# A change to a kernel

A Trainium2 kernel in raw Bass. Each change is traced through the code before it is run; then its result is given, and at the end why.

## The inputs

From the reference program:

~~~python
kernel_name = 'mk_vit_tower_cls_d1_tok_img1024_r4_ad4f4f'
~~~

The reference program's inputs, by name, type and shape:

~~~text
x: float32 [32, 64, 256, 4]
cls_tok: float32 [1, 1, 256]
L0_tok_Wq_w: float32 [64, 64]
L0_tok_Wq_b: float32 [64]
L0_tok_Wk_w: float32 [64, 64]
L0_tok_Wk_b: float32 [64]
L0_tok_Wv_w: float32 [64, 64]
L0_tok_Wv_b: float32 [64]
L0_tok_w_bias: float32 [256, 256]
L0_tok_out_w: float32 [256, 256]
L0_tok_out_b: float32 [256]
L0_tok_ln_g: float32 [256]
L0_tok_ln_b: float32 [256]
L0_tok_local_mask: bool [256, 256]
L0_attn_basis_q: float32 [32, 256]
L0_attn_phase_q: float32 [256, 32]
L0_attn_amp_q: float32 [256, 32]
L0_attn_basis_k: float32 [32, 256]
L0_attn_phase_k: float32 [256, 32]
L0_attn_amp_k: float32 [256, 32]
L0_attn_basis_v: float32 [32, 256]
L0_attn_phase_v: float32 [256, 32]
L0_attn_amp_v: float32 [256, 32]
L0_attn_basis_o: float32 [32, 256]
L0_attn_phase_o: float32 [256, 32]
L0_attn_amp_o: float32 [256, 32]
L0_ffn_w12: float32 [8, 512, 256]
L0_ffn_w3: float32 [8, 256, 256]
L0_ffn_shared_w1: float32 [1024, 256]
L0_ffn_shared_w2: float32 [1024, 256]
L0_ffn_shared_w3: float32 [256, 1024]
L0_ffn_router_w: float32 [8, 256]
L0_ffn_expert_bias: float32 [8]
~~~

## The kernel

This version passes the check below. Parts that the changes do not touch are left out, as marked.

~~~python
from contextlib import ExitStack
import numpy as np
import concourse.bass as bass
from concourse import mybir
F32 = mybir.dt.float32
F32R = mybir.dt.float32r
U8 = mybir.dt.uint8
ALU = mybir.AluOpType
ACT = mybir.ActivationFunctionType
AX_X = mybir.AxisListType.X
B, C, L, H = 32, 64, 256, 4
D = C * H
P = 128
LT = L // P
FT = D // P
NH, HD, HARM = 16, 16, 32
SLOT = 32
# ... lines 18 to 21 left out
STACKED = 3 * HD
G2 = NH * SLOT2 // P
NP = L + 2
N = L + 1
CLS = L
# ... lines 27 to 35 left out
def build(nc, a, out):
    with ExitStack() as whole:
        def sem(name):
            return whole.enter_context(nc.semaphore(name))
# ... lines 40 to 42 left out
        eye = whole.enter_context(nc.sbuf_tensor("eye", [P, P], F32))
        mhalf = whole.enter_context(nc.sbuf_tensor("mhalf", [P, 2], F32))
        ps = whole.enter_context(nc.psum_tensor("ps", [P, 8, 512], F32))
        with ExitStack() as ctx:
            stage_a(nc, ctx, sem, a, hscr, mv3, rs3, eye, mhalf, ps)
        with ExitStack() as ctx:
            stage_b(nc, ctx, sem, a, out, hscr, mv3, rs3, eye, ps)
def stage_a(nc, ctx, sem, a, hscr, mv3, rs3, eye, mhalf, ps):
    def sb(name, shape, dt=F32):
        return ctx.enter_context(nc.sbuf_tensor(name, shape, dt))
# ... lines 53 to 56 left out
    def temp(*shape):
        at[0] += int(np.prod(shape))
        assert at[0] <= NH * LT * N
        names = "abc"[:len(shape)]
        return spare[:, at[0] - int(np.prod(shape)):at[0]].rearrange(
            "p (%s) -> p %s" % (" ".join(names), " ".join(names)), **dict(zip(names, shape)))
    wbT, mskf = temp(LT, L), temp(LT, L)
    phs, amp, tr, tn = temp(D), temp(D), temp(D), temp(D)
    bdf = temp(2, FT, P)
    bdm = temp(FT, P)
# ... lines 67 to 72 stand in the diff
    wqr = sb("wqr", [P, 2, 2, P], F32R)
    idr = sb("idr", [P, C], F32R)
    browr = sb("browr", [2 * SLOT, H * 2 * C + D], F32R)
# ... lines 76 to 82 left out
    basT = sb("basT", [P, FT, 3 * HARM])
    basoT = sb("basoT", [P, FT, 3 * HARM])
    W = sb("W", [P, D])
    Wz = sb("Wz", [3 * HARM, 3, D])
# ... lines 87 to 91 left out
    clsrs = sb("clsrs", [1, 1])
# ... lines 93 to 116 left out
    zT = sb("zT", [P, FT, N])
    rT = sb("rT", [3 * HARM, NP])
    qhi = [sb("qhi", [P, FT, NP], F32R)] * 2
    qlo = [sb("qlo", [P, FT, NP], F32R)] * 2
    khi = [sb("khi%d" % p, [P, FT, NP], F32R) for p in range(2)]
    klo = [sb("klo%d" % p, [P, FT, NP], F32R) for p in range(2)]
    q2 = [sb("q2_%d" % p, [P, G2, NP], F32R) for p in range(U)]
    km = [sb("km_%d" % p, [P, 2, G2, NP], F32R) for p in range(2)]
    bdh = sb("bdh", [P, 2, FT, P], F32R)
    bdl = sb("bdl", [P, 2, FT, P], F32R)
    negr = [sb("negr%d" % p, [P, NP], F32R) for p in range(2)]
    negc_ok = sem("negc_ok")
    negc = sb("negc", [NH, 1])
# ... lines 130 to 134 left out
    va = [sb("va%d" % p, [P, LT, NH, SLOT]) for p in range(2)]
    mx = sb("mx", [P, LT, NH])
    pcs = [sb("pcs%d" % p, [STACKED, NP], F32R) for p in range(2)]
    pce = sb("pce", [NH, NP])
    pcl = sb("pcl", [NH, NP], F32R)
    pcr = [sb("pcr%d" % p, [NH, N]) for p in range(2)]
# ... lines 141 to 146 left out
    (c_load, c_set, d_step, half_ok, mask_ok, wb_ok, ew_ok, arg_ok, cos_ok, w_ok, clsvar_ok, clsrs_ok, clsz_ok, clsT_ps,
     clsT_ok, clsr_ps, clsr_ok, clsqkv_ps, spread_ok) = (
        sem(x) for x in ("c_load", "c_set", "d_step", "half_ok", "mask_ok", "wb_ok", "ew_ok", "arg_ok", "cos_ok", "w_ok",
                         "clsvar_ok", "clsrs_ok", "clsz_ok", "clsT_ps", "clsT_ok", "clsr_ps", "clsr_ok", "clsqkv_ps",
                         "spread_ok"))
    x_in, h2_out, cls_in = sem("x_in"), sem("h2_out"), sem("cls_in")
    xround_ok, xsp_ok, mixw_ok = sem("xround_ok"), sem("xsp_ok"), sem("mixw_ok")
    q_ps, kv_ps, ek_ok, tq_ok, ekv_ok, sum_ps = (sem(x) for x in ("q_ps", "kv_ps", "ek_ok", "tq_ok", "ekv_ok", "sum_ps"))
    y_step, y_ok, h_ps, ln1, hn_ok, h_st, ln2, z_ok, zt_ps, zt_ok = (
        sem(x) for x in ("y_step", "y_ok", "h_ps", "ln1", "hn_ok", "h_st", "ln2", "z_ok", "zt_ps", "zt_ok"))
    p1, p2, hg_ok = sem("p1"), sem("p2"), sem("hg_ok")
    root1, root2 = sem("root1"), sem("root2")
    pce_ok, pch_ok, pcl_ok, pcs_in = sem("pce_ok"), sem("pch_ok"), sem("pcl_ok"), sem("pcs_in")
    wo_in, wos_ok, vb_ok, vb_in, roh_ok = sem("wo_in"), sem("wos_ok"), sem("vb_ok"), sem("vb_in"), sem("roh_ok")
    r_ps, r_ok, qk_ps, v_ps, v_ok, hi_ok, lo_ok = (
        sem(x) for x in ("r_ps", "r_ok", "qk_ps", "v_ps", "v_ok", "hi_ok", "lo_ok"))
    ones_in, km_set = sem("ones_in"), sem("km_set")
# ... lines 164 to 169 stand in the diff
        sem(x) for x in ("s_ps", "s_ok", "pv_ps", "og_ok", "ot_ps", "rc_ok", "on_ok", "onT_ps", "onT_ok",
                         "ro_ps", "ro_ok", "o_ps", "h2_ok", "ln3", "clso_ok"))
    loads = [(wkv, a["wkv"]), (wq, a["wq"]), (idn, a["idn"]), (brow, a["brow"]), (bq, a["bq"]), (wbT, a["wbT"]), (mskT, a["mskT"]),
             (outw, a["outw"]), (lng, a["lng"]), (lnb, a["lnb"]), (basT, a["basT"]), (basoT, a["basoT"]),
             (phs, a["phs"]), (amp, a["amp"]), (bdm, a["bdm"]),
             (vbdm, a["vbdm"]), (eye, a["eye"]), (clsr, a["clsr"])]
    LOADED = 16 * len(loads)
    def bank(n, w=512):
        return ps[:, n, 0:w]
    def later(i):
# ... lines 180 to 188 stand in the diff
    PLACES = (((0, 1), (2,)), ((0, 2), (1,)))
    MAXROW = SLOT2 + STACKED
    HALF = G2 // FT
    QAT = [FT * (g % HALF) + g // HALF for g in range(G2)]
    def has(i):
        return not isinstance(i, int) or 0 <= i < B
# ... lines 195 to 204 left out
    def _(sp):
        for k in range(2):
            sp.dma_start(xs[k * C:(k + 1) * C, :],
# ... lines 208 to 213 stand in the diff
            for k in range(2):
                sp.dma_start(t[MAXROW + k:MAXROW + k + 1, k, :, :].bitcast(F32),
                             oner[0:24, 0:G2 * NP // 24].bitcast(F32)).then_inc(ones_in, 16)
        sp.wait_ge(w_ok, 1)
        for k in range(3):
            sp.dma_start(wo3[k * HARM:(k + 1) * HARM, :], W[3 * HARM:P, :]).then_inc(wo_in, 16)
        sp.wait_ge(vb_ok, 2)
        for place, part in ((0, vbh), (1, vbh), (2, vbd)):
            sp.dma_start(vbds[HD * place:HD * (place + 1), :, :].bitcast(F32), part.bitcast(F32)).then_inc(vb_in, 16)
        sp.dma_start(hscr[B], h2[:]).then_inc(h2_out, 16)
        def spread_q(j, p):
            sp.wait_ge(lo_ok, 2 * j + 2)
            for part, places in zip((qhi, qlo), PLACES[0]):
                for place in places:
                    for k in range(2):
                        row = SLOT2 * k + HD * place
                        sp.dma_start(q2[p % U][row:row + HD, :, :].rearrange("d (j w) l -> d j (w l)", w=FT).bitcast(F32),
                                     part[p % 2][SLOT2 * k:SLOT2 * (k + 1), :, :].rearrange("p w l -> p (w l)").bitcast(F32)
                                     ).then_inc(q_in, 16)
        def spread_k(j, p, f):
            if not isinstance(j, int) or j >= 2:
                sp.wait_ge(s_ps, SN * (j - 2) + SN // FT * (f + 1))
            for part, places in zip((khi, klo), PLACES[1]):
                for place in places:
                    for k in range(2):
                        row = SLOT2 * k + HD * place
# ... lines 240 to 253 stand in the diff
                sp.wait_ge(h2_ok, b)
# ... lines 255 to 270 stand in the diff
        sp.wait_ge(h2_ok, B + 1)
        sp.dma_start(hscr[B], h2[:]).then_inc(h2_out, 16)
        sp.wait_ge(h2_out, 16 * (B + 2))
    @block.tensor
# ... lines 275 to 282 stand in the diff
                        last = pe.matmul(ps[:, 2, f * L:(f + 1) * L], wqr[:, term, hh, :], xh[p % 2][:, 2 * f + hh, :],
                                         start=(hh == 0 and term == 0), stop=(hh == 1 and term == 1))
            last.then_inc(q_ps, 1)
        def mixer_kv(j, p, t):
            if t == 1:
                pe.wait_ge(tq_ok, j + 1)
            pe.matmul(ps[:, 3 - t, :], oner[:], browr[:, 0:H * 2 * C], start=True, stop=False, skip_group_check=True)
            for h in range(H):
                for term in range(2):
                    last = pe.matmul(ps[:, 3 - t, h * 2 * C:(h + 1) * 2 * C], xh[p % 2][:, h, t * P:(t + 1) * P],
                                     wkvr[:, term, :], start=False, stop=(h == H - 1 and term == 1),
                                     skip_group_check=True)
            last.then_inc(kv_ps, 1)
        def mixer_sum(j, n):
            pe.wait_ge(ek_ok, 2 * j + 2)
            pe.wait_ge(ekv_ok, 2 * j + 1 + n)
            for f in range(FT):
                for s in range(LT):
                    last = pe.matmul(ps[:, 3 - n, f * L:(f + 1) * L], (ek, ekv)[n][:, s, f * P:(f + 1) * P],
                                     ewT[:, s, :], start=(s == 0), stop=(s == LT - 1))
            last.then_inc(sum_ps, 1)
        def mixer_out(j, p, t):
            if t == 0:
                pe.wait_ge(y_ok, j + 1)
            o = ps[:, 3, t * D:(t + 1) * D]
            pe.matmul(o, oner[:], browr[:, H * 2 * C:], start=True, stop=False, skip_group_check=True)
            for h in range(H):
                pe.matmul(o[:, h * C:(h + 1) * C], xh[p % 2][:, h, t * P:(t + 1) * P], idr[:], start=False, stop=False,
                          skip_group_check=True)
            for f in range(FT):
                last = pe.matmul(o, rden[:, f, t * P:(t + 1) * P], outw[:, f, :], start=False, stop=(f == FT - 1),
                                 skip_group_check=True)
            if t == LT - 1:
# ... lines 316 to 353 stand in the diff
                pe.wait_ge(q_in, 16 * DMAS * (m + 1))
# ... lines 355 to 367 stand in the diff
        def scores(b, p, n):
            g, t, k = n // (2 * LT), n // 2 % LT, n % 2
            if n == 0:
                pe.wait_ge(negm_in, 32 * b + 32)
            if k == 0 and (n > 0 or later(b)):
                pe.wait_ge(s_ok, b * PAIRS + n // 2)
            pe.matmul(ps[:, 4 + k, 0:NP], km[p % 2][0:MAXROW + 2, k, g, t * P:(t + 1) * P], q2[p % U][0:MAXROW + 2, QAT[g], :],
                      start=True, stop=True).then_inc(s_ps, 1)
        def values(b, p, g):
            pe.wait_ge(s_ok, b * PAIRS + LT * HPG // 2 * (g + 1))
            if g == 0:
                if later(b):
                    pe.wait_ge(h2_ok, b)
                pe.wait_ge(pcs_in, 32 * b + 32)
                pe.wait_ge(v_ok, b + 1)
# ... lines 383 to 416 left out
        pe.wait_ge(c_load, LOADED)
# ... lines 418 to 432 left out
        pe.matmul(ps[0:NH, 3, 0:D], rbc[:], Wz[:, 2, :], start=True,
                  stop=True).then_inc(clsqkv_ps, 1)
        def step(b, p):
            for n in range(NH):
                todo = list(range(mx_upto[n], mx_upto[n + 1])) if has(b + 1) else []
                if todo:
                    maxima(b + 1, p + 1, todo[0])
# ... lines 440 to 456 stand in the diff
                        out_resonances(b - 1)
                    if n == 5:
                        attend_out(b - 1)
# ... lines 460 to 487 stand in the diff
        pe.wait_ge(ones_in, 16 * 2 * 2)
        pe.wait_ge(vb_in, 16 * 3)
# ... lines 490 to 492 left out
        for g in range(G):
            last = pe.transpose(ps[0:B, 3, g * P:(g + 1) * P], clso[:, g, :], eye[:])
# ... lines 495 to 507 left out
    def _(act):
        def mixer_gate(j):
            act.wait_ge(q_ps, j + 1)
            act.activation(tq[:].rearrange("p f l -> p (f l)"), bank(2), ACT.Tanh, bias=bqh[:], scale=0.5).then_inc(tq_ok, 1)
        def mixer_exp(j, t):
            act.wait_ge(kv_ps, 2 * j + t + 1)
            kv = bank(3 - t).rearrange("p (h w) -> p h w", h=H)
# ... lines 515 to 526 stand in the diff
            act.activation(pT[:, 2 * g:2 * g + 2, t, :], ps[:, 4:6, 0:N], ACT.Exp, scale=HD ** -0.5).then_inc(s_ok, 1)
        def take_group(b, g):
# ... lines 529 to 531 left out
            act.activation(og[:, g, :], ps[:, 7, 0:N], ACT.Copy).then_inc(og_ok, 1)
        def mixer_norm(b, p):
            act.wait_ge(p1, b + 1)
            if not isinstance(b, int) or b >= U:
                act.wait_ge(h2_ok, b - U + 1)
            for t in range(LT):
                act.activation(hres[p % U][:, t, :], ps[:, 3, t * D:(t + 1) * D], ACT.Identity, bias=nb[:, t:t + 1],
                               scale=rs[:, t:t + 1]).then_inc(hn_ok, 1)
        def attn_norm(b, p):
            act.wait_ge(p2, b + 1)
            for t in range(LT):
# ... lines 543 to 561 stand in the diff
                    if n == 4:
                        act.wait_ge(ro_ps, b)
# ... lines 564 to 597 stand in the diff
        act.activation(ewT[:], wbT[:], ACT.Exp).then_inc(ew_ok, 1)
        act.wait_ge(clsT_ps, 1)
        act.activation(zT[:, :, CLS:N], ps[:, 6, 0:FT].rearrange("p (f o) -> p f o", o=1), ACT.Copy).then_inc(clsT_ok, 1)
        act.wait_ge(clsr_ps, 1)
        act.activation(rT[:, CLS:NP], ps[0:3 * HARM, 5, 16:17].broadcast_to([3 * HARM, 2]), ACT.Copy).then_inc(clsr_ok, 1)
        steps_of(act, step)
        act.wait_ge(onT_ps, B + 1)
        act.activation(onT[:, :, 0:B], ps[:, 5, 0:FT * B].rearrange("p (f b) -> p f b", f=FT), ACT.Copy).then_inc(onT_ok, 1)
        act.wait_ge(ro_ps, B + 1)
        act.activation(ro[:, 0:B], ps[0:3 * HARM, 6, 0:B], ACT.Copy).then_inc(roh_ok, 1)
    @block.vector
    def _(dve):
        def mixer_ekv(j, t):
            dve.wait_ge(ek_ok, 2 * j + t + 1)
            kv = bank(3 - t).rearrange("p (h w) -> p h w", h=H)
            dve.tensor_tensor(ekv[:, t, :].rearrange("p (h w) -> p h w", h=H), kv[:, :, C:2 * C],
                              ek[:, t, :].rearrange("p (h w) -> p h w", h=H), ALU.mult).then_inc(ekv_ok, 1)
        def mixer_inverse(j, f):
            if f == 0:
                dve.wait_ge(sum_ps, 2 * j + 1)
            dve.reciprocal(rden[:, f, :], ps[:, 3, f * L:(f + 1) * L]).then_inc(y_step, 1)
        def mixer_y(j):
            dve.wait_ge(sum_ps, 2 * j + 2)
            dve.wait_ge(tq_ok, j + 1)
            flat = lambda t: t[:].rearrange("p f l -> p (f l)")
            dve.scalar_tensor_tensor(out=flat(tq), in0=flat(tq), scalar=1.0, in1=bank(2), op0=ALU.add,
                                     op1=ALU.mult).then_inc(y_step, 1)
            dve.wait_ge(y_step, 3 * j + 3)
            dve.scalar_tensor_tensor(out=flat(rden), in0=flat(tq), scalar=0.5, in1=flat(rden), op0=ALU.mult,
                                     op1=ALU.mult).then_inc(y_ok, 1)
        def mixer_stats(b):
            dve.wait_ge(h_ps, b + 1)
            for t in range(LT):
                dve.bn_stats(st[:, t, :], ps[:, 3, t * D:(t + 1) * D]).then_inc(ln1, 1)
            dve.wait_ge(ln1, b * 5 + 2)
            dve.memset(tick[:], 0.0)
            for t in range(LT):
                dve.bn_aggr(mv[:, t, :], st[:, t, :]).then_inc(ln1, 1)
            dve.wait_ge(ln1, b * 5 + 4)
            dve.tensor_scalar(rs[:], mv[:, :, 1], EPS, None, ALU.add).then_inc(ln1, 1)
        def attn_stats(b, p):
            dve.wait_ge(h_st, b + 1)
            for t in range(LT):
                dve.bn_stats(st2[:, t, :], hres[p % U][:, t, :]).then_inc(ln2, 1)
            dve.wait_ge(ln2, b * 5 + 2)
            dve.memset(tick[:], 0.0)
            for t in range(LT):
                dve.bn_aggr(mv2[:, t, :], st2[:, t, :]).then_inc(ln2, 1)
            dve.wait_ge(ln2, b * 5 + 4)
            dve.tensor_scalar(rs2[:], mv2[:, :, 1], EPS, None, ALU.add).then_inc(ln2, 1)
        def out_low(b):
            dve.wait_ge(roh_ok, b + 1)
            dve.tensor_tensor(ro[HARM:2 * HARM, :], ps[HARM:2 * HARM, 7, 0:L], ro[HARM:2 * HARM, :], ALU.subtract).then_inc(ro_ok, 1)
# ... lines 651 to 668 stand in the diff
            dve.wait_ge(ot_ps, b * LT + t + 1)
            o = ps[:, 7, :].rearrange("p (h s) -> p h s", s=SLOT)
            dve.reciprocal(rc[:, t * NH:(t + 1) * NH], o[:, :, HD]).then_inc(rc_ok, 1)
            dve.wait_ge(rc_ok, b * LT + t + 1)
            dve.tensor_tensor(on[:, t, :].rearrange("p (h d) -> p h d", d=HD), o[:, :, 0:HD],
                              rc[:, t * NH:(t + 1) * NH].rearrange("p (x o) -> p x o", o=1).broadcast_to([P, NH, HD]),
                              ALU.mult).then_inc(on_ok, 1)
            if t == LT - 1:
                dve.tensor_copy(clso[:, :, bass.ds(b, 1)], og[:, :, CLS:N]).then_inc(clso_ok, 1)
        def residual(b, p):
# ... lines 679 to 681 left out
            dve.tensor_tensor(flat(h2), bank(7), flat(hres[p % U]), ALU.add).then_inc(h2_ok, 1)
        def ffn_stats(b):
# ... lines 684 to 690 left out
            dve.wait_ge(ln3, b * 5 + 4)
            dve.tensor_copy(mv3[:, bass.ds(b * LT, LT), :].rearrange("p t m -> p (t m)"),
# ... lines 693 to 727 stand in the diff
        dve.memset(mhalf[:], -0.5).then_inc(half_ok, 1)
        dve.memset(clso[:], 0.0).then_inc(clso_ok, 1)
        dve.memset(Wz[:], 0.0)
        dve.memset(one1[:], 1.0)
        for t in negr:
# ... lines 733 to 740 left out
        dve.memset(va[1][:], 0.0).then_inc(d_step, 1)
        dve.wait_ge(d_step, 1)
        dve.memset(va[0][:, :, :, HD:HD + 1], 1.0)
        dve.memset(va[1][:, :, :, HD:HD + 1], 1.0).then_inc(c_set, 1)
        dve.wait_ge(c_load, LOADED)
        steps = [1]
        def chain(ins):
            steps[0] += 1
            ins.then_inc(d_step, 1)
            dve.wait_ge(d_step, steps[0])
        dve.tensor_copy(mskf[:], mskT[:]).then_inc(mask_ok, 1)
        chain(dve.tensor_scalar(tn[:], phs[:], 1.0 / (2 * np.pi), ROUND, ALU.mult, ALU.add))
        chain(dve.tensor_scalar(tr[:], tn[:], ROUND, None, ALU.subtract))
        chain(dve.scalar_tensor_tensor(out=tn[:], in0=tr[:], scalar=-TWO_PI_1, in1=phs[:], op0=ALU.mult, op1=ALU.add))
        chain(dve.scalar_tensor_tensor(out=W[:], in0=tr[:], scalar=-TWO_PI_2, in1=tn[:], op0=ALU.mult, op1=ALU.add))
        chain(dve.scalar_tensor_tensor(out=tn[:], in0=tr[:], scalar=-TWO_PI_3, in1=W[:], op0=ALU.mult, op1=ALU.add))
        chain(dve.scalar_tensor_tensor(out=W[:], in0=tn[:], scalar=-1.0, in1=tn[:], op0=ALU.mult, op1=ALU.max))
        dve.tensor_scalar(tn[:], W[:], -1.0, float(np.pi / 2), ALU.mult, ALU.add).then_inc(arg_ok, 1)
        chain(dve.bn_stats(clsst[:], clsr[:]))
        chain(dve.bn_aggr(clsmv[:], clsst[:]))
        dve.tensor_scalar(clsrs[:], clsmv[:, 1:2], EPS, None, ALU.add).then_inc(clsvar_ok, 1)
        dve.wait_ge(clsrs_ok, 1)
        dve.tensor_scalar(clsz[:], clsr[:], clsmv[:, 0:1], clsrs[:], ALU.subtract, ALU.mult).then_inc(clsz_ok, 1)
# ... lines 764 to 770 left out
        dve.tensor_copy(Wz[2 * HARM:3 * HARM, 2, :], W[2 * HARM:3 * HARM, :]).then_inc(w_ok, 1)
# ... lines 772 to 775 left out
        dve.tensor_scalar(bqh[:], bq[:], 0.5, None, ALU.mult)
        chain(dve.tensor_copy(browr[:], brow[0:2 * SLOT, :]))
        dve.tensor_tensor(wkvr[:, 1, :], wkv[:, 1, :], wkvr[:, 1, :], ALU.subtract)
        dve.tensor_tensor(wqr[:, 1, :, :], wq[:, 1, :, :], wqr[:, 1, :, :], ALU.subtract)
        dve.tensor_tensor(browr[SLOT:2 * SLOT, :], brow[SLOT:2 * SLOT, :], browr[SLOT:2 * SLOT, :],
                          ALU.subtract).then_inc(mixw_ok, 1)
# ... lines 782 to 787 stand in the diff
        chain(last)
        chain(dve.tensor_copy(bdh[:], bdf[:]))
        dve.tensor_tensor(bdl[:].rearrange("p a f h -> p (a f h)"), bdf[:].rearrange("p a f h -> p (a f h)"),
                          bdh[:].rearrange("p a f h -> p (a f h)"), ALU.subtract)
        dve.tensor_copy(vbd[:, :, HD], vbdm[:].rearrange("p (h d) -> p h d", d=HD)[:, :, 0])
        chain(dve.tensor_tensor(vbd[:, :, 0:HD], ps[0:NH, 3, 0:D].rearrange("p (h d) -> p h d", d=HD),
                                vbdm[:].rearrange("p (h d) -> p h d", d=HD), ALU.mult))
        dve.tensor_copy(vbh[:], vbd[:]).then_inc(vb_ok, 1)
        dve.wait_ge(vb_ok, 1)
        dve.tensor_tensor(vbd[:].bitcast(F32R), vbd[:], vbh[:], ALU.subtract).then_inc(vb_ok, 1)
        dve.wait_ge(wo_in, 16 * 3)
        chain(dve.tensor_copy(wos[:], wo3[0:3 * HARM, :]))
        dve.tensor_tensor(wos[2 * HARM:3 * HARM, :], wo3[2 * HARM:3 * HARM, :], wos[2 * HARM:3 * HARM, :],
                          ALU.subtract).then_inc(wos_ok, 1)
# ... lines 802 to 806 left out
        dve.reciprocal(rc[0:B, 0:NH], o[:, :, HD]).then_inc(rc_ok, 1)
        dve.wait_ge(rc_ok, LT * B + 1)
        dve.tensor_tensor(on[0:B, 0, :].rearrange("p (h d) -> p h d", d=HD), o[:, :, 0:HD],
                          rc[0:B, 0:NH].rearrange("p (x o) -> p x o", o=1).broadcast_to([B, NH, HD]),
                          ALU.mult).then_inc(on_ok, 1)
# ... lines 812 to 826 left out
    def _(pool):
        flat = lambda t: t[:].rearrange("p t d -> p (t d)")
        def split_x(j, p):
            pool.wait_ge(x_in, 32 * j + 32)
# ... lines 831 to 836 left out
            pool.tensor_tensor(xh[p % 2][C:P, :, :], rows[C:P, :, :], xh[p % 2][C:P, :, :],
                               ALU.subtract).then_inc(xsp_ok, 1)
            pool.wait_ge(xsp_ok, j + 1)
        def mixer_affine(b, p):
            pool.wait_ge(ln1, b * 5 + 5)
            pool.tensor_tensor(nb[:], mv[:, :, 0], mneg[:], ALU.mult).then_inc(root1, 1)
            pool.tensor_tensor(rs[:], rs[:], mhalf[:], ALU.pow).then_inc(root1, 1)
            pool.wait_ge(root1, 2 * b + 2)
            pool.tensor_tensor(nb[:], nb[:], rs[:], ALU.mult).then_inc(p1, 1)
            pool.wait_ge(hn_ok, b * 2 + 2)
# ... lines 847 to 852 stand in the diff
            pool.wait_ge(root2, 2 * b + 2)
# ... lines 854 to 873 stand in the diff
            if has(j):
# ... lines 875 to 880 stand in the diff
        with pool.Fori(0, B // U - 3) as i:
# ... lines 882 to 886 left out
        pool.tensor_tensor(rs3[:], rs3[:], mh65[:], ALU.pow)
def stage_b(nc, ctx, sem, a, out, hscr, mv3, rs3, eye, ps):
    def sb(name, shape, dt=F32):
        return ctx.enter_context(nc.sbuf_tensor(name, shape, dt))
# ... lines 891 to 906 left out
    before = sb("before", [P, ONE, NE])
# ... lines 908 to 964 left out
        sem(x) for x in ("hb_in", "z3_ok", "zt3_ps", "zhi_ok", "zlo_ok", "lg_ps", "th_ok", "gt_step", "gate_ok",
                         "pos_ps", "rt_step", "idx_ok", "base_ok", "kept"))
# ... lines 967 to 972 left out
    def later(k):
        return not isinstance(k, int) or k > 0
# ... lines 975 to 981 left out
    with nc.Block() as block:
# ... lines 983 to 1011 left out
        def _(pe):
            def turn(k, p):
                pe.wait_ge(z3_ok, k + 1)
                if later(k):
                    pe.wait_ge(zlo_ok, k)
                for f in range(FT):
                    for t in range(LT):
                        last = pe.transpose(ps[:, 0, f * L + t * P:f * L + (t + 1) * P], z3[p][:, t, f * P:(f + 1) * P],
                                            eye[:])
                last.then_inc(zt3_ps, 1)
            def router(k):
# ... lines 1023 to 1026 left out
                for t in range(LT):
                    mm = [(z_, w_, f) for z_, w_ in ((zhi[0], rwh), (zlo[0], rwh), (zhi[0], rwl)) for f in range(FT)]
# ... lines 1029 to 1073 left out
        def _(dve):
# ... lines 1075 to 1136 left out
            def low(k):
                dve.wait_ge(zhi_ok, k + 1)
                dve.tensor_tensor(zlo[0][:].rearrange("p f l -> p (f l)"), ps[:, 0, :],
                                  zhi[0][:].rearrange("p f l -> p (f l)"), ALU.subtract).then_inc(zlo_ok, 1)
# ... lines 1141 to 1163 left out
            def chain(ins):
                n[0] += 1
                ins.then_inc(tab_step, 1)
                dve.wait_ge(tab_step, n[0])
# ... lines 1168 to 1236 left out
        sem(x) for x in ("xt_ps", "xhi_ok", "xlo_ok", "x12_ps", "xs_ok", "xu_ok", "xh_ps", "xhh_ok", "xhl_ok",
                         "xy_ps", "xy_ok"))
    with nc.Block() as block:
# ... lines 1240 to 1277 left out
        def _(pe):
            def unit_of(i):
                return pe.value_load(units[0:1, i:i + 1], min_val=NS, max_val=NU - 1) if valid(i) else None
            def step(i, p, unit_in, unit_out):
# ... lines 1282 to 1289 left out
                if valid(i - 2):
# ... lines 1291 to 1294 left out
                    mm = [(h_, w_, c) for h_, w_ in ((hhi, whi), (hlo, whi), (hhi, wlo)) for c in range(2)]
# ... lines 1296 to 1309 left out
                if valid(i):
# ... lines 1311 to 1314 left out
                    mm = [(z_, w_, f) for z_, w_ in ((zhi, whi), (zlo, whi), (zhi, wlo)) for f in range(FT)]
# ... lines 1316 to 1374 left out
        sem(x) for x in ("z_ok3", "t3_ps", "hi3_ok", "lo3_ok", "hid_ps", "sil_ok", "uu_ok", "hhi_ok", "hlo_ok",
                         "out_ps", "acc_ok", "out_d"))
# ... lines 1377 to 1379 left out
    with nc.Block() as block:
# ... lines 1381 to 1403 left out
        def _(pe):
            def turn(k):
                pe.wait_ge(z_ok3, k + 1)
                if later(k):
                    pe.wait_ge(lo3_ok, k)
                for f in range(FT):
                    for t in range(LT):
                        last = pe.transpose(ps[:, 6, f * L + t * P:f * L + (t + 1) * P], z3[0][:, t, f * P:(f + 1) * P],
                                            eye[:])
                last.then_inc(t3_ps, 1)
            def hidden(k, p, u):
# ... lines 1415 to 1419 left out
                for c in range(2):
                    for m in range(2):
                        mm = [(w_, z_, f) for w_, z_ in ((whi, zhi[p]), (wlo, zhi[p]), (whi, zlo[p])) for f in range(FT)]
# ... lines 1423 to 1427 left out
            def output(k, u):
# ... lines 1429 to 1432 left out
                for t in range(LT):
                    mm = [(h_, w_, c) for h_, w_ in ((hhi, whi), (hlo, whi), (hhi, wlo)) for c in range(2)]
# ... lines 1435 to 1541 left out
def layout(i):
# ... lines 1543 to 1560 left out
    o["wbT"] = tiles(t["tok_w_bias"].T)
# ... lines 1562 to 1565 left out
    o["basT"] = tiles(np.concatenate([t["attn_basis_" + n].T for n in "qkv"], axis=1))
# ... lines 1567 to 1570 left out
    col = np.arange(P)
# ... lines 1572 to 1593 left out
    o["before"] = f(np.tile((e[None] < e[:, None]).astype(np.float32)[None], (P, LT, 1)))
# ... lines 1595 to 1613 left out
~~~

## The check

Each version is built for the chip and then run in the instruction-level simulator with its race detector on. The run must end, and the outputs must be finite and agree with the reference within bounds. A version can fail by a data race, a semaphore race, a deadlock, NaN or inf, wrong values, a read of memory that it has not written, or a refusal by the build. The simulator fills memory that was never written with NaN and refuses most reads of bytes that still belong to an earlier tile. The race detector takes semaphore waits and drains, with what follows from them, as order. Queue order serves between TensorE's matmuls and transposes, except in the row-tile case below; on another engine it does not order a compute instruction's write after an earlier compute instruction's read, whatever the distance. It also counts as data races, when nothing orders them, two engines on one PSUM bank and 32-partition quadrant, reads included; two matmuls from different row tiles of one tiling mode into one bank and quadrant; and two Pool instructions in which different Q7 cores both read or both write the same 16 partitions, the cores being counted from each operand's start partition. A wait on an engine's compute instruction covers its earlier compute instructions. Most reads of SBUF or PSUM bytes last written under another tensor's name are refused, padding included.

## Change 1, to the kernel above

~~~diff
--- before.py
+++ after.py
@@ -67,6 +67,8 @@
     wkv, wq, idn = temp(2, 2 * C), temp(2, 2, P), temp(C)
     brow = temp(H * 2 * C + D)
     bq = temp(1)
+    clsh = temp(2, FT).bitcast(F32R)
+    clsl = temp(2, FT).bitcast(F32R)
     xs = sb("xs", [P, L * H])
     xh = [sb("xh%d" % p, [P, H, L], F32R) for p in range(2)]
     wkvr = sb("wkvr", [P, 2, 2 * C], F32R)
@@ -164,6 +166,7 @@
     q_in = sem("q_in")
     k_in = [sem("k_in%d" % n) for n in range(FT)]
     negm_in = sem("negm_in")
+    cl_ps, cl_ok = sem("cl_ps"), sem("cl_ok")
     mx_ps, mx_ok, mt_ps, negm_ok = (sem(x) for x in ("mx_ps", "mx_ok", "mt_ps", "negm_ok"))
     pcr_ok, pc_ok = sem("pcr_ok"), sem("pc_ok")
     s_ps, s_ok, pv_ps, og_ok, ot_ps, rc_ok, on_ok, onT_ps, onT_ok, ro_ps, ro_ok, o_ps, h2_ok, ln3, clso_ok = (
@@ -180,9 +183,8 @@
         return not isinstance(i, int) or i > 0
     SN = LT * NH
     PAIRS = LT * G2
-    MXN = PAIRS + 2
-    VALUES_AT = (6, 9, 12)
-    MX_AT = [2, 2, 1, 2, 2, 1, 0, 0, 0, 1, 2, 1, 2, 0, 0, 0]
+    VALUES_AT = (6, 10, 13)
+    MX_AT = [2, 2, 1, 1, 1, 0, 0, 0, 2, 2, 1, 2, 2, 0, 0, 0]
     mx_upto = [sum(MX_AT[:n]) for n in range(NH + 1)]
     assert mx_upto[NH] == PAIRS
     DMAS = 2 * STACKED // HD
@@ -208,6 +210,10 @@
                          a["x"][0:1].rearrange("n c l h -> (n c) (l h)")).then_inc(x_in, 16)
         for dst, src in loads:
             sp.dma_start(dst[:], src).then_inc(c_load, 16)
+        sp.wait_ge(xsp_ok, 1)
+        for k in range(2):
+            sp.dma_start(xs[k * C:(k + 1) * C, :],
+                         a["x"][1:2].rearrange("n c l h -> (n c) (l h)")).then_inc(x_in, 16)
         sp.wait_ge(half_ok, 1)
         sp.wait_ge(km_set, 2)
         for t in km:
@@ -240,14 +246,13 @@
                         sp.dma_start(km[p % 2][row:row + HD, k, HALF * f:HALF * (f + 1), :].rearrange("d j l -> d (j l)").bitcast(F32),
                                      part[p % 2][SLOT2 * k:SLOT2 * (k + 1), f, :].bitcast(F32)).then_inc(k_in[f], 16)
         def step(b, p):
-            if has(b + 4):
-                if later(b + 4):
-                    sp.wait_ge(xsp_ok, b + 4)
-                for k in range(2):
-                    sp.dma_start(xs[k * C:(k + 1) * C, :],
-                                 a["x"][bass.ds(b + 4, 1)].rearrange("n c l h -> (n c) (l h)")).then_inc(x_in, 16)
             if has(b + 1):
                 spread_k(b + 1, p + 1, 1)
+            if has(b):
+                sp.wait_ge(pch_ok, b + 1)
+                sp.dma_start(pcs[p % 2][2 * HD:3 * HD, :].bitcast(F32), pcs[p % 2][0:HD, :].bitcast(F32)).then_inc(pcs_in, 16)
+                sp.wait_ge(pcl_ok, b + 1)
+                sp.dma_start(pcs[p % 2][HD:2 * HD, :].bitcast(F32), pcl[:].bitcast(F32)).then_inc(pcs_in, 16)
             if has(b + 2):
                 spread_q(b + 2, p + 2)
             if has(b - 1):
@@ -255,16 +260,17 @@
                 sp.dma_start(hscr[bass.ds(b - 1, 1)].rearrange("n p t d -> p (n t) d"), h2[:]).then_inc(h2_out, 16)
             if has(b + 2):
                 spread_k(b + 2, p + 2, 0)
+            if has(b + 5):
+                sp.wait_ge(xsp_ok, b + 5)
+                for k in range(2):
+                    sp.dma_start(xs[k * C:(k + 1) * C, :],
+                                 a["x"][bass.ds(b + 5, 1)].rearrange("n c l h -> (n c) (l h)")).then_inc(x_in, 16)
             if has(b + 1):
                 sp.wait_ge(negm_ok, b + 2)
                 for k in range(2):
                     row = MAXROW + k
                     sp.dma_start(q2[(p + 1) % U][row:row + 1, :, :].bitcast(F32),
                                  negr[(p + 1) % 2][k:NH:2, :].bitcast(F32)).then_inc(negm_in, 16)
-                sp.wait_ge(pch_ok, b + 2)
-                sp.dma_start(pcs[(p + 1) % 2][2 * HD:3 * HD, :].bitcast(F32), pcs[(p + 1) % 2][0:HD, :].bitcast(F32)).then_inc(pcs_in, 16)
-                sp.wait_ge(pcl_ok, b + 2)
-                sp.dma_start(pcs[(p + 1) % 2][HD:2 * HD, :].bitcast(F32), pcl[:].bitcast(F32)).then_inc(pcs_in, 16)
         steps_of(sp, step, B // U - 2)
         sp.wait_ge(zt_ps, B)
         sp.dma_start(z[:, 0, :], a["cls32"]).then_inc(cls_in, 16)
@@ -275,8 +281,6 @@
     def _(pe):
         def mixer_q(j, p):
             pe.wait_ge(xsp_ok, j + 1)
-            if later(j):
-                pe.wait_ge(lo_ok, 2 * j)
             for f in range(FT):
                 for hh in range(2):
                     for term in range(2):
@@ -316,38 +320,42 @@
                 last.then_inc(h_ps, 1)
         def turn(j):
             pe.wait_ge(z_ok, j + 1)
+            if later(j):
+                pe.wait_ge(v_ok, j)
             for f in range(FT):
                 for t in range(LT):
-                    last = pe.transpose(ps[:, 2, f * L + t * P:f * L + (t + 1) * P], z[:, t, f * P:(f + 1) * P], eye[:])
+                    last = pe.transpose(ps[:, 6, f * L + t * P:f * L + (t + 1) * P], z[:, t, f * P:(f + 1) * P], eye[:])
             last.then_inc(zt_ps, 1)
         def resonances(j):
             pe.wait_ge(zt_ok, j + 1)
             for f in range(FT):
-                last = pe.matmul(ps[0:3 * HARM, 3, 0:L], basT[:, f, :], zT[:, f, 0:L], start=(f == 0), stop=(f == FT - 1))
+                last = pe.matmul(ps[0:3 * HARM, 6, 0:L], basT[:, f, :], zT[:, f, 0:L], start=(f == 0), stop=(f == FT - 1))
             last.then_inc(r_ps, 1)
         def heads_qk(j, n):
             if n == 0:
                 pe.wait_ge(r_ok, j + 1)
-                if later(j):
-                    pe.wait_ge(v_ok, j)
             else:
                 pe.wait_ge(lo_ok, 2 * j + 1)
             for f in range(FT):
-                last = pe.matmul(ps[:, 2 + f, 0:NP], Wz[:, n, f * P:(f + 1) * P], rT[:], start=True, stop=True)
+                last = pe.matmul(ps[:, 6, f * L:(f + 1) * L], Wz[:, n, f * P:(f + 1) * P], rT[:, 0:L], start=True, stop=True)
             last.then_inc(qk_ps, 1)
         def heads_v(m):
+            pe.wait_ge(r_ok, m + 1)
+            if has(m + 1):
+                pe.wait_ge(cl_ok, 2 * m + 2)
             for t in range(LT):
-                last = pe.matmul(ps[:, 2, t * D:(t + 1) * D], rT[:, t * P:(t + 1) * P], Wz[:, 2, :], start=True, stop=True)
+                last = pe.matmul(ps[:, 6, t * D:(t + 1) * D], rT[:, t * P:(t + 1) * P], Wz[:, 2, :], start=True, stop=True)
             last.then_inc(v_ps, 1)
         def cls_tiles(m, p, n):
-            pe.wait_ge(lo_ok, 2 * m + 2)
-            if later(m):
-                pe.wait_ge(negm_ok, m)
+            if n == 0:
+                pe.wait_ge(lo_ok, 2 * m + 2)
+            else:
+                pe.wait_ge(cl_ok, 2 * m + 1)
             hi, lo = ((khi, klo), (qhi, qlo))[n]
             mm = [(x, y, f) for x, y in ((bdh, hi), (bdh, lo), (bdl, hi)) for f in range(FT)]
             for i, (x, y, f) in enumerate(mm):
-                last = pe.matmul(ps[:, n, 0:NP], x[:, n, f, :], y[p % 2][:, f, :], start=(i == 0), stop=(i == len(mm) - 1))
-            last.then_inc(mx_ps, 1)
+                last = pe.matmul(ps[:, 6, 0:NP], x[:, n, f, :], y[p % 2][:, f, :], start=(i == 0), stop=(i == len(mm) - 1))
+            last.then_inc(cl_ps, 1)
         def maxima(m, p, i):
             g, t = i // LT, i % LT
             if i == 0:
@@ -355,13 +363,16 @@
                 pe.wait_ge(k_in[0], 16 * DMAS * (m + 1))
             if i == PAIRS // 2:
                 pe.wait_ge(k_in[1], 16 * DMAS * (m + 1))
-            pe.wait_ge(mx_ok, m * MXN + i + 2)
+            if i > 0 or later(m):
+                pe.wait_ge(mx_ok, m * PAIRS + i)
+            if i == 0 and later(m):
+                pe.wait_ge(negm_ok, m)
             for k in range(2):
                 last = pe.matmul(ps[:, k, 0:NP], q2[p % U][0:MAXROW, QAT[g], t * P:(t + 1) * P], km[p % 2][0:MAXROW, k, g, :],
                                  start=True, stop=True)
             last.then_inc(mx_ps, 1)
         def turn_maxima(m):
-            pe.wait_ge(mx_ok, m * MXN + MXN)
+            pe.wait_ge(mx_ok, m * PAIRS + PAIRS)
             for t in range(LT):
                 last = pe.transpose(ps[0:NH, 0, t * P:(t + 1) * P], mx[:, t, :], eye[:])
             last.then_inc(mt_ps, 1)
@@ -440,17 +451,21 @@
                 if has(b):
                     scores(b, p, 2 * n)
                     scores(b, p, 2 * n + 1)
-                if n == 1 and has(b + 2):
-                    turn(b + 2)
-                if n == 2 and has(b + 2):
-                    heads_qk(b + 2, 0)
-                if len(todo) > 1:
-                    maxima(b + 1, p + 1, todo[1])
+                if has(b + 2):
+                    if n == 2:
+                        turn(b + 2)
+                    if n == 3:
+                        resonances(b + 2)
+                    if n in (4, 5):
+                        heads_qk(b + 2, n - 4)
                 if has(b - 1):
                     if n == 0:
                         values(b - 1, p - 1, G - 1)
                     if n in (1, 2):
                         turn_values(b - 1, n - 1)
+                if len(todo) > 1:
+                    maxima(b + 1, p + 1, todo[1])
+                if has(b - 1):
                     if n == 3:
                         turn_back(b - 1)
                     if n == 4:
@@ -460,28 +475,21 @@
                 if has(b) and n in VALUES_AT:
                     values(b, p, VALUES_AT.index(n))
                 if has(b + 1):
-                    if n == 1:
-                        if has(b + 2):
-                            pe.wait_ge(zt_ok, b + 3)
+                    if n == 0:
                         heads_v(b + 1)
                     if n == 13:
                         turn_maxima(b + 1)
-                if has(b + 2):
+                if has(b + 2) and n in (14, 15):
+                    cls_tiles(b + 2, p + 2, n - 14)
+                if has(b + 3):
                     if n == 1:
-                        resonances(b + 2)
-                    if n == 3:
-                        heads_qk(b + 2, 1)
-                    if n in (14, 15):
-                        cls_tiles(b + 2, p + 2, n - 14)
-                if has(b + 3):
-                    if n == 4:
                         mixer_q(b + 3, p + 3)
-                    if n in (5, 6):
-                        mixer_kv(b + 3, p + 3, n - 5)
-                    if n in (7, 8):
-                        mixer_sum(b + 3, n - 7)
-                    if n in (10, 11):
-                        mixer_out(b + 3, p + 3, n - 10)
+                    if n in (2, 3):
+                        mixer_kv(b + 3, p + 3, n - 2)
+                    if n in (4, 5):
+                        mixer_sum(b + 3, n - 4)
+                    if n in (8, 9):
+                        mixer_out(b + 3, p + 3, n - 8)
         pe.wait_ge(ew_ok, 1)
         pe.wait_ge(mixw_ok, 1)
         pe.wait_ge(spread_ok, 1)
@@ -515,12 +523,13 @@
             act.activation(ek[:, t, :].rearrange("p (h w) -> p h w", h=H), kv[:, :, 0:C], ACT.Exp).then_inc(ek_ok, 1)
         def turned(j):
             act.wait_ge(zt_ps, j + 1)
-            act.activation(zT[:, :, 0:L], bank(2).rearrange("p (f l) -> p f l", f=FT), ACT.Copy).then_inc(zt_ok, 1)
+            act.activation(zT[:, :, 0:L], bank(6).rearrange("p (f l) -> p f l", f=FT), ACT.Copy).then_inc(zt_ok, 1)
         def high(j, p, n):
             act.wait_ge(qk_ps, 2 * j + n + 1)
             if n == 0 and later(j):
                 act.wait_ge(q_in, 16 * DMAS * j)
-            act.activation((qhi, khi)[n][p % 2][:], ps[:, 2:4, 0:NP], ACT.Copy).then_inc(hi_ok, 1)
+            act.activation((qhi, khi)[n][p % 2][:, :, 0:L], bank(6).rearrange("p (f l) -> p f l", f=FT),
+                           ACT.Copy).then_inc(hi_ok, 1)
         def exps(b, n):
             g, t = n // LT, n % LT
             act.wait_ge(s_ps, b * SN + 2 * n + 2)
@@ -543,19 +552,42 @@
                 last = act.activation(z[:, t, :], hres[p % U][:, t, :], ACT.Identity, bias=nb2[:, t:t + 1],
                                       scale=rs2[:, t:t + 1])
             last.then_inc(z_ok, 1)
+        def cls_exp(m, p):
+            act.wait_ge(pcr_ok, m + 1)
+            if later(m):
+                act.wait_ge(pcl_ok, m)
+            act.activation(pce[:, 0:N], pcr[p % 2][:], ACT.Exp, scale=HD ** -0.5).then_inc(pce_ok, 1)
+            act.wait_ge(pce_ok, m + 1)
+            act.activation(pcs[p % 2][0:HD, :], pce[:], ACT.Copy).then_inc(pch_ok, 1)
         def step(b, p):
             for n in range(NH):
-                if n == 0 and has(b + 2):
-                    attn_norm(b + 2, p + 2)
                 if has(b):
                     exps(b, n)
-                if n == 1 and has(b + 2):
-                    turned(b + 2)
-                if n == 2 and has(b + 2):
-                    high(b + 2, p + 2, 0)
                 if has(b - 1):
                     if n == 0:
                         take_group(b - 1, G - 1)
+                if n == 0 and has(b):
+                    cls_exp(b, p)
+                if has(b + 1) and n == 1:
+                    act.wait_ge(v_ps, b + 2)
+                    act.activation(va[(p + 1) % 2][:, :, :, 0:HD],
+                                   bank(6).rearrange("p (t h d) -> p t h d", t=LT, h=NH), ACT.Copy).then_inc(v_ok, 1)
+                if has(b + 2):
+                    if n == 1:
+                        attn_norm(b + 2, p + 2)
+                    if n == 2:
+                        turned(b + 2)
+                    if n == 3:
+                        act.wait_ge(r_ps, b + 3)
+                        act.activation(rT[:, 0:L], ps[0:3 * HARM, 6, 0:L], ACT.Copy).then_inc(r_ok, 1)
+                    if n in (4, 5):
+                        high(b + 2, p + 2, n - 4)
+                if has(b + 3):
+                    if n == 1:
+                        mixer_gate(b + 3)
+                    if n in (2, 3):
+                        mixer_exp(b + 3, n - 2)
+                if has(b - 1):
                     if n == 3:
                         act.wait_ge(onT_ps, b)
                         act.activation(onT[:].rearrange("p f l -> p (f l)"), bank(7), ACT.Copy).then_inc(onT_ok, 1)
@@ -564,34 +596,11 @@
                         act.activation(ro[:], ps[0:3 * HARM, 7, 0:L], ACT.Copy).then_inc(roh_ok, 1)
                 if has(b) and n in VALUES_AT:
                     take_group(b, VALUES_AT.index(n))
-                if has(b + 1):
-                    if n == 1:
-                        act.wait_ge(v_ps, b + 2)
-                        act.activation(va[(p + 1) % 2][:, :, :, 0:HD],
-                                       bank(2).rearrange("p (t h d) -> p t h d", t=LT, h=NH), ACT.Copy).then_inc(v_ok, 1)
-                    if n == 13:
-                        act.wait_ge(mt_ps, b + 2)
-                        act.activation(negr[(p + 1) % 2][0:NH, 0:L], ps[0:NH, 0, 0:L], ACT.Copy).then_inc(negm_ok, 1)
-                    if n == 15:
-                        act.wait_ge(pcr_ok, b + 2)
-                        if has(b):
-                            act.wait_ge(pcl_ok, b + 1)
-                        act.activation(pce[:, 0:N], pcr[(p + 1) % 2][:], ACT.Exp, scale=HD ** -0.5).then_inc(pce_ok, 1)
-                        act.wait_ge(pce_ok, b + 2)
-                        act.activation(pcs[(p + 1) % 2][0:HD, :], pce[:], ACT.Copy).then_inc(pch_ok, 1)
-                if has(b + 2):
-                    if n == 1:
-                        act.wait_ge(r_ps, b + 3)
-                        act.activation(rT[:, 0:L], ps[0:3 * HARM, 3, 0:L], ACT.Copy).then_inc(r_ok, 1)
-                    if n == 3:
-                        high(b + 2, p + 2, 1)
-                if has(b + 3):
-                    if n == 4:
-                        mixer_gate(b + 3)
-                    if n in (5, 6):
-                        mixer_exp(b + 3, n - 5)
-                    if n == 12:
-                        mixer_norm(b + 3, p + 3)
+                if has(b + 3) and n == 12:
+                    mixer_norm(b + 3, p + 3)
+                if has(b + 1) and n == 13:
+                    act.wait_ge(mt_ps, b + 2)
+                    act.activation(negr[(p + 1) % 2][0:NH, 0:L], ps[0:NH, 0, 0:L], ACT.Copy).then_inc(negm_ok, 1)
         act.wait_ge(arg_ok, 1)
         act.activation(tr[:], tn[:], ACT.Sin).then_inc(cos_ok, 1)
         act.wait_ge(wb_ok, 1)
@@ -651,18 +660,20 @@
         def low(j, p, n):
             dve.wait_ge(hi_ok, 2 * j + n + 1)
             hi, lo = ((qhi, qlo), (khi, klo))[n]
-            dve.tensor_tensor(lo[p % 2][:], ps[:, 2:4, 0:NP], hi[p % 2][:], ALU.subtract).then_inc(lo_ok, 1)
-        def cls_tiles(m, p):
-            dve.wait_ge(mx_ps, m * MXN + 1)
-            dve.tensor_reduce(negc[:], ps[0:NH, 0, 0:N], AX_X, ALU.max, negate=True).then_inc(negc_ok, 1)
-            dve.wait_ge(negc_ok, m + 1)
-            dve.tensor_copy(negr[p % 2][0:NH, CLS:N], negc[:]).then_inc(mx_ok, 1)
-            dve.wait_ge(mx_ps, m * MXN + 2)
-            if later(m - 1):
-                dve.wait_ge(pce_ok, m - 1)
-            dve.tensor_copy(pcr[p % 2][:], ps[0:NH, 1, 0:N]).then_inc(mx_ok, 1)
+            dve.tensor_tensor(lo[p % 2][:, :, 0:L], bank(6).rearrange("p (f l) -> p f l", f=FT), hi[p % 2][:, :, 0:L],
+                              ALU.subtract).then_inc(lo_ok, 1)
+        def cls_tiles(m, p, n):
+            dve.wait_ge(cl_ps, 2 * m + n + 1)
+            if n == 0:
+                dve.tensor_reduce(negc[:], ps[0:NH, 6, 0:N], AX_X, ALU.max, negate=True).then_inc(negc_ok, 1)
+                dve.wait_ge(negc_ok, m + 1)
+                dve.tensor_copy(negr[p % 2][0:NH, CLS:N], negc[:]).then_inc(cl_ok, 1)
+            else:
+                if later(m - 1):
+                    dve.wait_ge(pce_ok, m - 1)
+                dve.tensor_copy(pcr[p % 2][:], ps[0:NH, 6, 0:N]).then_inc(cl_ok, 1)
         def maxima(m, i):
-            dve.wait_ge(mx_ps, m * MXN + i + 3)
+            dve.wait_ge(mx_ps, m * PAIRS + i + 1)
             g, t = i // LT, i % LT
             dve.tensor_reduce(mx[:, t, 2 * QAT[g]:2 * QAT[g] + 2], ps[:, 0:2, 0:N], AX_X, ALU.max, negate=True).then_inc(mx_ok, 1)
         def normalise(b, t):
@@ -693,35 +704,39 @@
                             mvb[:].rearrange("p t m -> p (t m)")).then_inc(ln3, 1)
         def step(b, p):
             for n in range(NH):
-                if has(b + 1):
-                    for i in range(mx_upto[n], mx_upto[n + 1]):
-                        maxima(b + 1, i)
+                todo = list(range(mx_upto[n], mx_upto[n + 1])) if has(b + 1) else []
+                if todo:
+                    maxima(b + 1, todo[0])
+                if has(b - 1) and n in (1, 2):
+                    normalise(b - 1, n - 1)
+                if len(todo) > 1:
+                    maxima(b + 1, todo[1])
+                if has(b + 3) and n in (2, 3):
+                    mixer_ekv(b + 3, n - 2)
                 if has(b + 2) and n == 4:
-                    low(b + 2, p + 2, 1)
+                    low(b + 2, p + 2, 0)
+                if has(b - 1) and n == 4:
+                    out_low(b - 1)
+                if n == 5:
+                    if has(b + 3):
+                        mixer_inverse(b + 3, 0)
+                    if has(b + 2):
+                        low(b + 2, p + 2, 1)
+                    if has(b + 3):
+                        mixer_inverse(b + 3, 1)
+                if has(b + 3) and n == 7:
+                    mixer_y(b + 3)
                 if has(b - 1):
-                    if n == 4:
-                        out_low(b - 1)
-                    if n in (1, 2):
-                        normalise(b - 1, n - 1)
-                    if n == 5:
+                    if n == 7:
                         residual(b - 1, p - 1)
-                    if n == 6:
+                    if n == 8:
                         ffn_stats(b - 1)
-                if has(b + 2) and n == 2:
-                    low(b + 2, p + 2, 0)
-                if has(b + 2) and n == 15:
-                    cls_tiles(b + 2, p + 2)
-                if has(b + 3):
-                    if n in (5, 6):
-                        mixer_ekv(b + 3, n - 5)
-                    if n in (7, 8):
-                        mixer_inverse(b + 3, n - 7)
-                    if n == 9:
-                        mixer_y(b + 3)
-                    if n == 11:
-                        mixer_stats(b + 3)
-                    if n == 14:
-                        attn_stats(b + 3, p + 3)
+                if has(b + 3) and n == 10:
+                    mixer_stats(b + 3)
+                if has(b + 2) and n in (14, 15):
+                    cls_tiles(b + 2, p + 2, n - 14)
+                if has(b + 3) and n == 15:
+                    attn_stats(b + 3, p + 3)
         dve.memset(oner[:].bitcast(F32), 1.0)
         dve.memset(h2[:], 0.0)
         dve.memset(mh65[:], -0.5)
@@ -782,6 +797,12 @@
         dve.wait_ge(clsr_ok, 1)
         dve.tensor_copy(rbc[:], rT[:, CLS:N].broadcast_to([3 * HARM, NH])).then_inc(clsr_ok, 1)
         dve.wait_ge(clsqkv_ps, 1)
+        chain(dve.tensor_copy(clsh[:], ps[:, 4, 0:2 * FT].rearrange("p (n f) -> p n f", n=2)))
+        chain(dve.tensor_tensor(clsl[:], ps[:, 4, 0:2 * FT].rearrange("p (n f) -> p n f", n=2), clsh[:], ALU.subtract))
+        for n, parts in enumerate(((qhi[:1], qlo[:1]), (khi, klo))):
+            for part, col in zip(parts, (clsh, clsl)):
+                for t in part:
+                    dve.tensor_copy(t[:, :, L:NP], col[:, n, :].rearrange("p (f o) -> p f o", o=1).broadcast_to([P, FT, NP - L]))
         for n in range(2):
             for f in range(FT):
                 last = dve.tensor_scalar(bdf[:, n, f, :], bdm[:, f, :], ps[:, 4, n * FT + f:n * FT + f + 1], None, ALU.mult)
@@ -847,6 +868,7 @@
             pool.tensor_tensor(flat(hres[p % U]), flat(hres[p % U]), lng[:], ALU.mult).then_inc(hg_ok, 1)
             pool.wait_ge(hg_ok, b + 1)
             pool.tensor_tensor(flat(hres[p % U]), flat(hres[p % U]), lnb[:], ALU.add).then_inc(h_st, 1)
+        def attn_root(b):
             pool.wait_ge(ln2, b * 5 + 5)
             pool.tensor_tensor(nb2[:], mv2[:, :, 0], mneg[:], ALU.mult).then_inc(root2, 1)
             pool.tensor_tensor(rs2[:], rs2[:], mhalf[:], ALU.pow).then_inc(root2, 1)
@@ -854,20 +876,13 @@
             pool.tensor_tensor(nb2[:], nb2[:], rs2[:], ALU.mult).then_inc(p2, 1)
         def cls_keys(m, p):
             pool.wait_ge(negm_ok, m + 1)
-            pool.wait_ge(mx_ok, m * MXN + 2)
+            pool.wait_ge(cl_ok, 2 * m + 2)
             pool.tensor_tensor(pcr[p % 2][:], pcr[p % 2][:], negr[p % 2][0:NH, 0:N], ALU.add).then_inc(pcr_ok, 1)
+        def cls_low(m, p):
             pool.wait_ge(pch_ok, m + 1)
             if later(m):
                 pool.wait_ge(pcs_in, 32 * m)
             pool.tensor_tensor(pcl[:], pce[:], pcs[p % 2][0:HD, :], ALU.subtract).then_inc(pcl_ok, 1)
-        for t in km:
-            pool.memset(t[:].bitcast(F32), 0.0).then_inc(km_set, 1)
-        pool.wait_ge(mask_ok, 1)
-        pool.wait_ge(c_load, LOADED)
-        pool.tensor_tensor(wbT[:], wbT[:], mskf[:], ALU.mult).then_inc(wb_ok, 1)
-        pool.wait_ge(half_ok, 1)
-        pool.wait_ge(clsvar_ok, 1)
-        pool.tensor_tensor(clsrs[:], clsrs[:], mhalf[0:1, 0:1], ALU.pow).then_inc(clsrs_ok, 1)
         def batch(j, p):
             if has(j + 1):
                 split_x(j + 1, p + 1)
@@ -875,6 +890,18 @@
                 mixer_affine(j, p)
             if has(j - 2):
                 cls_keys(j - 2, p - 2)
+            if has(j):
+                attn_root(j)
+            if has(j - 2):
+                cls_low(j - 2, p - 2)
+        pool.wait_ge(half_ok, 1)
+        for t in km:
+            pool.memset(t[:].bitcast(F32), 0.0).then_inc(km_set, 1)
+        pool.wait_ge(mask_ok, 1)
+        pool.wait_ge(c_load, LOADED)
+        pool.tensor_tensor(wbT[:], wbT[:], mskf[:], ALU.mult).then_inc(wb_ok, 1)
+        pool.wait_ge(clsvar_ok, 1)
+        pool.tensor_tensor(clsrs[:], clsrs[:], mhalf[0:1, 0:1], ALU.pow).then_inc(clsrs_ok, 1)
         split_x(0, 0)
         for j in range(2 * U):
             batch(j, j)
~~~

### Trace

1. The diff in order.
   - `clsh`, `clsl`: temps of 4 floats.
   - Semaphores `cl_ps`, `cl_ok`; `MXN` goes; new `VALUES_AT`, `MX_AT`.
   - SP: x[1] loads in the prologue, `pcs` copies move to the head of step b, loads run at b+5.
   - PE: `mixer_q` loses its `lo_ok` wait; `turn`, `resonances`, `heads_qk`, `heads_v`, `cls_tiles` move to bank 6; `maxima` gets new counts; slots are reordered.
   - ACT: bank 6 reads, `high` writes columns 0:L, `cls_exp` moves to step b.
   - DVE: `low` on 0:L, `cls_tiles` split in two, reordered step, setup copies of the class columns.
   - Pool: `attn_root` and `cls_low` split off, setup reordered.

2. Temps and constants. Listed temps sum to 1024+1024+512+256+256+512+64+768+1 = 4417, plus 8, against 16*2*257 = 8224. The new `MX_AT` sums to 2+2+1+1+1+2+2+1+2+2 = 16 = PAIRS. Both asserts hold.

3. Class columns. Who writes `khi[:, :, L:NP]` now that `high` and `low` stop at L? DVE writes them in setup for qhi, qlo, both khi and both klo; `qhi[:1]` suffices because qhi is one buffer twice. `clsh` and `clsl` are each chained before use. Bank 4 columns 0:4 are the ones `bdf` reads as `n * FT + f`, after `clsqkv_ps`. `cls_tiles` pairs bdh[:,0] with khi, so n=0 is the query, which matches. Readers follow `lo_ok`, a later DVE increment. The temps die before `exps(0)` writes, because PE passes `vb_in` before its steps.

4. Bank 6 chain in step b, m=b+1, j=b+2. `heads_v(m)` at n=0 is read by ACT (`v_ok`); `turn(j)` waits `v_ok` j = b+2. `resonances` waits `zt_ok`, `heads_qk(0)` waits `r_ok`, `heads_qk(1)` waits `lo_ok` 2j+1, `cls_tiles` 0 waits `lo_ok` 2j+2, and tile 1 waits `cl_ok` 2j+1. `heads_v` of the next step waits `cl_ok` 2m+2, but only `if has(m + 1)`.

5. Does `heads_v(31)` race with DVE's read of class tile 1 of m=31? The guard is false at m=31. In step 30, n=0, PE issues `maxima(31, 0)`, scores, values, `maxima(31, 1)`, then `heads_v(31)`. `maxima(31, 1)` waits `mx_ok` 31*16+1, set by DVE's `maxima(31, 0)`, which follows the `pcr` copy on DVE. A wait on an engine's compute instruction covers its earlier compute instructions, so this is ordered.

6. In the steps, banks 2 and 3 now serve the mixer alone. `mixer_q(j)` writes bank 2 after PE's `mixer_out(j-1)` waited `y_ok`, past DVE's read. `mixer_kv(j, 0)` writes bank 3 at n=2 with no wait of its own. Could ACT's `mixer_norm(j-1)` still read? `turn(b+2)` precedes it at n=2 and waits `z_ok`, after `attn_norm(b+2)`, which is after `mixer_norm(b+2)` on ACT. DVE's stats come before p1. The Trainium skill makes two engines on one bank and quadrant a collision; these semaphores separate them. Setup reads of bank 3 lie before `vb_ok` 2, hence `vb_in`.

7. Banks 0 and 1. `maxima(m,0)` waits `mx_ok` 16m and `negm_ok` m, so ACT's read of the transposed maxima is done. Afterwards each waits `mx_ok` 16m+i. DVE waits `mx_ps` 16m+i+1. `turn_maxima` between m and m+1 increments `mt_ps`, so the counts agree.

8. `negr` and `negc`. DVE writes negr[m%2] column CLS at step m-2, n=14. Pool and SP readers of m-2: PE passed `negm_in` at `scores(m-2, 0)` and `pcs_in` at n=6, which implies Pool's key add. `negc` reuse follows PE's wait on `cl_ok` 2(m-1)+1. For negr's DMA, `negm_ok` follows `mt_ps`, which follows `mx_ok`, covering DVE's column.

9. `pcs`. ACT overwrites pcs[b%2] after `take_group(b-1, 3)`, later than all values of b-2. Could `pcs_in` 32m on Pool be met by copy one of m while copy two of m-1 is open? Copy one of m needs `pch_ok` m+1, after `exps(m, 0)`, after PE's `values(m-1, 0)` saw 32m. No mixed increments. `pce` rewrite waits `pcl_ok` m.

10. x loads. Prologue x[1] waits `xsp_ok` 1; Pool's `split_x(0, 0)` needs half_ok, mask_ok, c_load, clsvar_ok, all independent of SP's later lines. x(2) at b=-3 waits `xsp_ok` 2, from batch(0). Does b+5 overrun in the dynamic loop, where `has` is always true? `steps_of` and U are left out. The SP-only count `B // U - 2` fits U=4 and a loop starting at 1, ending at 24, so 29. Other layouts would be tighter; this cannot be fully settled.

11. Deadlock, middle step b. PE n=6 `values(b, 0)` waits `h2_ok` b, from `residual` at DVE n=7. DVE at n=5..7 has no maxima; it needs `sum_ps` 2j+2 and `o_ps` from PE n=5, both issued. It also waits `pcs_in`: SP needs pch (ACT n=0) and pcl (Pool after `attn_root(b+2)`, fed by DVE's previous step). SP reaches this after `spread_k(b+1, 1)`, which needs only scores of b-1. `maxima` i=8 at n=8 has its k_in[1]. `spread_q(b+2)` needs DVE n=5, `spread_k(b+2, 0)` scores through n=7. ACT n=1 `attn_norm` needs p2 from the earlier step. DVE n=4 `out_low` needs ACT n=4, fed by PE n=4. No cycle.

12. First and last trips. On PE, b=-3 runs only the mixer of 0; b=-2 runs `turn(0)` to `cls_tiles(0)`; b=-1 has `cl_ok` 2 for `heads_v(0)`. At b=31 `cls_exp` gets batch(33), as `cls_keys` did. khi[p%2] reuse at j: PE already waited k_in for j-2 before `qk_ps`. `va` reuse follows `take_group`. rs2 and nb2 rewrites follow h_st, after ACT's n=12, later than `attn_norm`.

13. Forecast: nothing printed breaks. The riskiest new access is `heads_v(31)` over bank 6 without its `cl_ok` wait, closed by `pe.wait_ge(mx_ok, m * PAIRS + i)` in `maxima(31, 1)`. The residual doubt is the unseen loop bound for b+5.

Verdict before the run: it passes the check (chance of passing: 80 in 100).

### Result

The version passed the check. It also gave the right result on a Trainium2 chip.

## Why change 1 passed

A near version failed with a data race:

~~~text
RaceCondition: Single-core race (core 0)
READ(mhalf) without proper synchronization with prior op WRITE(mhalf) which is DVE instruction #4, but this READ is only synchronized with DVE instructions through #0.
Prior Instruction I-3860 : DVE Memset out=[dt.float32@mhalf_set:[[2, 128], [1, 2]]] mode=Const constant=3204448256  update:S[half_ok]++1
Current Instruction I-5060 :  PL TensorTensor wait:S[x_in]>=32 out=[dt.float32@ptick_set:[[2, 128], [1, 2]]] in=[dt.float32@mhalf_set:[[2, 128], [1, 2]], dt.float32@mhalf_set:[[2, 128], [1, 2]]] op=AluOpType.add 
~~~

From that version to this one:

~~~diff
--- before.py
+++ after.py
@@ -895,4 +895,12 @@
             if has(j - 2):
                 cls_low(j - 2, p - 2)
+        pool.wait_ge(half_ok, 1)
+        for t in km:
+            pool.memset(t[:].bitcast(F32), 0.0).then_inc(km_set, 1)
+        pool.wait_ge(mask_ok, 1)
+        pool.wait_ge(c_load, LOADED)
+        pool.tensor_tensor(wbT[:], wbT[:], mskf[:], ALU.mult).then_inc(wb_ok, 1)
+        pool.wait_ge(clsvar_ok, 1)
+        pool.tensor_tensor(clsrs[:], clsrs[:], mhalf[0:1, 0:1], ALU.pow).then_inc(clsrs_ok, 1)
         split_x(0, 0)
         for j in range(2 * U):
~~~

Change 1 deletes the Pool setup block at its old place and re-creates it directly before `split_x(0, 0)`, now led by `pool.wait_ge(half_ok, 1)`. That wait orders DVE's `dve.memset(mhalf[:], -0.5).then_inc(half_ok, 1)` before any Pool read of `mhalf`.

The near version lacks the whole block. Its message names Pool's TensorTensor I-5060, which waits only for `S[x_in]>=32`, reads `mhalf` twice and writes `ptick`, against DVE Memset I-3860, which updates `half_ok`. `x_in` counts SP's DMAs and says nothing about DVE, so Pool is "only synchronized with DVE instructions through #0" while the memset is #4. I-5060 is likely in the left-out part of `split_x`, whose printed first line waits `x_in`.

The rule comes from the message and the check: a read on one engine of bytes written by another needs a wait leading back to the writer. The Trainium skill's overview likewise says that engines synchronize only through semaphores.

In the passing version the later `mask_ok` and `clsvar_ok` waits also cover the memset, since both increments come after it on DVE. The block's missing increments of `km_set`, `wb_ok` and `clsrs_ok` would also leave `sp.wait_ge(km_set, 2)` and other waits unmet in the near version; not run that far.

The trace in hindsight. The forecast was right. Step 10 came closest to the tested risk: it lists `half_ok` among the waits before `split_x(0, 0)`, but only to rule out a deadlock. It never asks who orders the first Pool read of `mhalf`.

The recounts agree: 4417 plus 8 floats against 8224, `MX_AT` summing to 16, and a wait of 31*16+1 = 497 in `maxima(31, 1)`, which does protect `heads_v(31)`.

Step 10 rested on a guess for U and the loop bounds in the left-out `steps_of`. The pass settles, for the simulator, that loads at b+5 stay in bounds; the chip gave the right result too.

To carry over. When a change moves or deletes an engine's setup block, list the waits inside it and check that each still precedes that engine's first read of a constant another engine writes, helper reads included.
